# A change to a kernel

A Trainium2 kernel in Tile. Each change is traced through the code before it is run; then its result is given, and at the end why.

## The inputs

From the reference program:

~~~python
kernel_name = 'mk_macaron_d2_jaxref_r8_3ea459'
~~~

The reference program's inputs, by name, type and shape:

~~~text
L0_attn_hidden_states: float32 [4, 512, 256]
L0_attn_Wq: float32 [256, 256]
L0_attn_Wk: float32 [256, 256]
L0_attn_Wv: float32 [256, 256]
L0_attn_Wo: float32 [256, 256]
L0_ffn_wq_gate: int32 [704, 256]
L0_ffn_s_gate: float32 [704]
L0_ffn_wq_up: int32 [704, 256]
L0_ffn_s_up: float32 [704]
L0_ffn_wq_down: int32 [256, 704]
L0_ffn_s_down: float32 [256]
L1_attn_Wq: float32 [256, 256]
L1_attn_Wkv: float32 [256, 128]
L1_attn_Wo: float32 [256, 256]
L1_attn_bo: float32 [256]
L1_ffn_w1: float32 [704, 256]
L1_ffn_w2: float32 [704, 256]
L1_ffn_w3: float32 [256, 704]
~~~

## The kernel

This version passes the check below.

~~~python
import math
from contextlib import ExitStack
import numpy as np
import concourse.bass as bass
import concourse.tile as tile
from concourse import mybir
from concourse.masks import make_identity
from concourse._compat import with_exitstack
F32 = mybir.dt.float32
FR = mybir.dt.float32r
BF = mybir.dt.bfloat16
I32 = mybir.dt.int32
AF = mybir.ActivationFunctionType
ALU = mybir.AluOpType
AX = mybir.AxisListType
PSUM = bass.MemoryType.PSUM
NB = 4
T = 512
NC = 4
D = 256
HID = 704
NMT = 11
EPS_LN = 1e-5
EPS_Q = 1e-8
NEG = -1e30
VS = 17
def merge(main, side):
    out, j = [], 0
    for i, f in enumerate(main):
        out.append(f)
        want = (i + 1) * len(side) // len(main)
        while j < want:
            out.append(side[j])
            j += 1
    out.extend(side[j:])
    return out
@with_exitstack
def macaron(ctx, tc, x, gu0, wd0, s0, sd0, wa0, wq1, wk1, wv1, wo1, bo1, gu1, wd1,
            cs, krow, qrow, out):
    nc = tc.nc
    V, S, G, PE, SY = nc.vector, nc.scalar, nc.gpsimd, nc.tensor, nc.sync
    con = ctx.enter_context(tc.tile_pool(name="con", bufs=1))
    wrk = ctx.enter_context(tc.tile_pool(name="wrk", bufs=2))
    drp = ctx.enter_context(tc.tile_pool(name="drp", bufs=2, space=bass.MemoryType.DRAM))
    pmm = ctx.enter_context(tc.tile_pool(name="pmm", bufs=3, space=PSUM))
    psc = ctx.enter_context(tc.tile_pool(name="psc", bufs=2, space=PSUM))
    pov = ctx.enter_context(tc.tile_pool(name="pov", bufs=1, space=PSUM))
    X = [con.tile([128, NC, D], F32, name=f"X{b}") for b in range(NB)]
    def load_x(b):
        SY.dma_start(X[b], x[b].rearrange("(c p) d -> p c d", p=128))
    load_x(0)
    ident = con.tile([128, 128], F32, name="ident")
    make_identity(nc, ident)
    identb = con.tile([128, 128], BF, name="identb")
    V.tensor_copy(identb, ident)
    mask = con.tile([128, 128], BF, name="mask")
    G.memset(mask, 0.0)
    G.affine_select(mask, mask, pattern=[[-1, 128]], compare_op=ALU.is_ge, fill=NEG,
                    base=0, channel_multiplier=1)
    maskT = con.tile([128, 128], BF, name="maskT")
    G.memset(maskT, 0.0)
    G.affine_select(maskT, maskT, pattern=[[1, 128]], compare_op=ALU.is_ge, fill=NEG,
                    base=0, channel_multiplier=-1)
    ones = con.tile([128, 128], F32, name="ones")
    G.memset(ones, 1.0)
    pw = con.tile([128, NC], F32, name="pw")
    G.memset(pw, -0.5)
    GU = [con.tile([128, 2, NMT * 128], FR, name=f"GU{i}") for i in range(2)]
    WD = [con.tile([128, 6, D], FR, name=f"WD{i}") for i in range(2)]
    s0t = con.tile([128, 12], F32, name="s0t")
    sgh = con.tile([128, 6], F32, name="sgh")
    sgu = con.tile([128, 6], F32, name="sgu")
    sdt = con.tile([128, D], F32, name="sdt")
    def load_ffn0():
        S.dma_start(s0t, s0)
        S.dma_start(sdt, sd0.rearrange("(o d) -> o d", o=1).to_broadcast([128, D]))
        V.tensor_scalar(sgh, s0t[:, 0:6], 0.5, None, ALU.mult)
        V.tensor_tensor(sgu, s0t[:, 0:6], s0t[:, 6:12], ALU.mult)
        G.tensor_scalar(sdt, sdt, 0.25, None, ALU.mult)
        for k in range(2):
            w = wrk.tile([128, NMT * 128], I32, tag="P", name=f"gus{k}", bufs=3)
            (SY if k else S).dma_start(w, gu0[:, k])
            V.tensor_scalar(GU[0][:, k], w, -128.0, None, ALU.add)
        w = wrk.tile([128, 6, D], I32, tag="P", name="wds", bufs=3)
        S.dma_start(w, wd0)
        G.tensor_scalar(WD[0], w, -128.0, None, ALU.add)
    def load_ffn1():
        ws = []
        for k in range(2):
            w = wrk.tile([128, NMT * 128], F32, tag="P", name=f"gu1s{k}", bufs=3)
            SY.dma_start(w, gu1[:, k])
            ws.append(w)
        wd = wrk.tile([128, 6, D], F32, tag="P", name="wd1s", bufs=3)
        SY.dma_start(wd, wd1)
        ab = con.tile([128, 50], F32, name="absum")
        G.memset(ab, 0.0)
        for k in range(2):
            V.tensor_reduce(ab[:, k * 10:k * 10 + 10],
                            ws[k][:, 0:1280].rearrange("p (m c) -> p m c", c=128),
                            AX.X, ALU.add, apply_absolute_value=True)
            V.tensor_reduce(ab[:, 20 + 2 * k:22 + 2 * k],
                            ws[k][:, 1280:1408].rearrange("p (m c) -> p m c", c=64),
                            AX.X, ALU.add, apply_absolute_value=True)
        V.tensor_reduce(ab[:, 24:34], wd[:, 0:5].rearrange("p k (h c) -> p k h c", c=128),
                        AX.X, ALU.add, apply_absolute_value=True)
        V.tensor_reduce(ab[0:64, 34:36], wd[0:64, 5].rearrange("p (h c) -> p h c", c=128),
                        AX.X, ALU.add, apply_absolute_value=True)
        sm = con.tile([128, 4], F32, name="abs3")
        abr = ab[:, 0:24].rearrange("p (m two) -> p two m", two=2)
        V.tensor_reduce(sm[:, 0:2], abr, AX.X, ALU.add)
        V.tensor_reduce(sm[:, 2:3], ab[:, 24:36], AX.X, ALU.add)
        pg = pmm.tile([128, 512], F32, tag="mm", name="pgam")
        PE.matmul(pg[:, 0:3], ones, sm[:, 0:3], start=True, stop=True)
        thr = con.tile([128, 6], F32, name="thr")
        V.tensor_scalar(thr[:, 0:3], pg[:, 0:3], 1.0 / (HID * D), EPS_Q, ALU.mult, ALU.add)
        V.tensor_scalar(thr[:, 3:6], thr[:, 0:3], -0.5, None, ALU.mult)
        V.tensor_scalar(thr[:, 0:3], thr[:, 0:3], 0.5, None, ALU.mult)
        def quant(dst, src, i, nm):
            a = wrk.tile([128, 512], F32, tag="tmp", name=nm, bufs=5)
            shp = src.shape
            n = int(np.prod(shp[1:]))
            av = a[:, :n]
            if len(shp) == 3:
                av = av.rearrange("p (m c) -> p m c", c=shp[2])
            V.tensor_scalar(av, src, thr[:, 3 + i:4 + i], None, ALU.is_lt)
            V.scalar_tensor_tensor(dst, src, thr[:, i:i + 1], av, ALU.is_gt, ALU.subtract)
        for k in range(2):
            for i in range(2):
                for m0, m1 in ((0, 3), (3, 5)):
                    sl = ws[k][:, 0:1280].rearrange("p (m two c) -> p two m c", two=2, c=128)
                    dl = GU[1][:, k, 0:1280].rearrange("p (m two c) -> p two m c", two=2, c=128)
                    quant(dl[:, i, m0:m1], sl[:, i, m0:m1], i, f"qa{k}{i}{m0}")
                c0 = 1280 + 64 * i
                quant(GU[1][:, k, c0:c0 + 64], ws[k][:, c0:c0 + 64], i, f"qb{k}{i}")
        for j in range(3):
            quant(WD[1][:, 2 * j:2 * j + 2], wd[:, 2 * j:2 * j + 2], 2, f"qd{j}")
    def split(dst, src, nm):
        S.copy(dst[0], src)
        V.tensor_tensor(dst[1], src, dst[0].bitcast(F32), ALU.subtract)
    cst = con.tile([128, 2, T], F32, name="cst")
    bot = con.tile([128, D], F32, name="bot")
    WA = {}
    def load_attn0():
        S.dma_start(cst, cs)
        WA[0] = []
        for h in range(4):
            w = wrk.tile([128, 2, D], F32, tag="P", name=f"wa0s{h}", bufs=3)
            S.dma_start(w, wa0[:, h])
            d = con.tile([128, 2, 2, D], FR, tag=f"wa{h}", name=f"wa0{h}", bufs=1)
            split([d[:, i] for i in range(2)], w, f"a0{h}")
            WA[0].append(d)
    def load_attn1():
        SY.dma_start(bot, bo1.rearrange("(o d) -> o d", o=1).to_broadcast([128, D]))
        WA[1] = []
        for h, (src, n) in enumerate(((wq1, D), (wk1, 64), (wv1, 64), (wo1, D))):
            w = wrk.tile([128, 2, n], F32, tag="P", name=f"w1s{h}", bufs=3)
            SY.dma_start(w, src)
            d = con.tile([128, 2, 2, n], FR, tag=f"wa{h}", name=f"wa1{h}", bufs=1)
            split([d[:, i] for i in range(2)], w, f"a1{h}")
            WA[1].append(d)
    Qs = [con.tile([128, 8, T], BF, name=f"Qs{i}") for i in range(2)]
    Ks = [con.tile([128, 8, T], BF, name=f"Ks{i}") for i in range(2)]
    VA = [con.tile([128, NC, 16 * VS + 16], F32, name=f"VA{i}") for i in range(2)]
    for v in VA:
        G.memset(v, 0.0)
        G.memset(v[:, :, 0:16 * VS].rearrange("p c (h e) -> p c h e", e=VS)[:, :, :, 16:17], 1.0)
    def layernorm(b, tag):
        xh = wrk.tile([128, 2, T], FR, tag="xh", name=f"xh{tag}")
        xl = wrk.tile([128, 2, T], FR, tag="xl", name=f"xl{tag}")
        mv = wrk.tile([128, NC, 2], F32, tag="mv", name=f"mv{tag}")
        rs = wrk.tile([128, NC], F32, tag="rs", name=f"rs{tag}")
        xn = [None] * NC
        def stats():
            for c in range(NC):
                bs = wrk.tile([128, 6], F32, tag="bs", name=f"bs{tag}{c}", bufs=4)
                V.bn_stats(bs, X[b][:, c])
                V.bn_aggr(mv[:, c], bs)
            G.tensor_scalar(rs, mv[:, :, 1], EPS_LN, None, ALU.add)
            G.tensor_tensor(rs, rs, pw, ALU.pow)
        def norm():
            for c in range(NC):
                xn[c] = wrk.tile([128, D], F32, tag="xn", name=f"xn{tag}{c}", bufs=4)
                G.tensor_scalar(xn[c], X[b][:, c], mv[:, c, 0:1], rs[:, c:c + 1],
                                ALU.subtract, ALU.mult)
        def tr(k):
            def f():
                p = pmm.tile([128, T], F32, tag="mm", name=f"lt{tag}{k}")
                for c in range(NC):
                    PE.transpose(p[:, c * 128:(c + 1) * 128], xn[c][:, k * 128:(k + 1) * 128], ident)
                S.copy(xh[:, k], p)
                V.tensor_tensor(xl[:, k], p, xh[:, k].bitcast(F32), ALU.subtract)
            return f
        return [stats, norm, tr(0), tr(1)], xh, xl
    def ffn(L, b, tag, last=False):
        th, xh, xl = layernorm(b, tag)
        hh = wrk.tile([128, 5, T], FR, tag="hh", name=f"hh{tag}", bufs=1)
        hl = wrk.tile([128, 5, T], FR, tag="hl", name=f"hl{tag}", bufs=1)
        h5 = wrk.tile([128, T], FR, tag="h5", name=f"h5{tag}", bufs=1)
        def mtile(m):
            p = pmm.tile([128, T], F32, tag="mm", name=f"p{tag}_{m}")
            n = 0
            for xx in (xh, xl):
                for k in range(2):
                    PE.matmul(p, GU[L][:, k, m * 128:(m + 1) * 128], xx[:, k],
                              start=n == 0, stop=n == 3)
                    n += 1
            return p
        def act(i):
            def f():
                if i < 5:
                    pg = mtile(2 * i)
                    pu = mtile(2 * i + 1)
                    r = 128
                    g, u = pg, pu
                else:
                    p = mtile(10)
                    r = 64
                    g, u = p[0:64], p[64:128]
                t = wrk.tile([128, T], F32, tag="tmp", name=f"t{tag}_{i}", bufs=5)[0:r]
                h = wrk.tile([128, T], F32, tag="tmp", name=f"h{tag}_{i}", bufs=5)[0:r]
                if L == 0:
                    a = wrk.tile([128, T], F32, tag="tmp", name=f"a{tag}_{i}", bufs=5)[0:r]
                    S.activation(t, g, AF.Tanh, scale=sgh[0:r, i:i + 1])
                    V.scalar_tensor_tensor(a, t, 1.0, g, ALU.add, ALU.mult)
                    V.scalar_tensor_tensor(h, a, sgu[0:r, i:i + 1], u, ALU.mult, ALU.mult)
                else:
                    S.activation(t, g, AF.Tanh, scale=0.5)
                    V.scalar_tensor_tensor(h, t, 1.0, u, ALU.add, ALU.mult)
                if i < 5:
                    S.copy(hh[:, i], h)
                    G.tensor_tensor(hl[:, i], h, hh[:, i].bitcast(F32), ALU.subtract)
                else:
                    S.copy(h5[0:64], h)
                    V.tensor_tensor(h5[64:128], h, h5[0:64].bitcast(F32), ALU.subtract)
            return f
        def down(c2):
            def f():
                p = pmm.tile([128, 2, D], F32, tag="mm", name=f"d{tag}_{c2}")
                for cc in range(2):
                    c = 2 * c2 + cc
                    ts = slice(c * 128, (c + 1) * 128)
                    lst = [(hh[:, i, ts], i) for i in range(5)] + [(hl[:, i, ts], i) for i in range(5)]
                    lst.append((h5[:, ts], 5))
                    for n, (l, i) in enumerate(lst):
                        PE.matmul(p[:, cc], l, WD[L][:, i], start=n == 0, stop=n == 10)
                xv = X[b][:, 2 * c2:2 * c2 + 2]
                if L == 0:
                    t = wrk.tile([128, 2, D], F32, tag="tmp", name=f"dt{tag}_{c2}", bufs=5)
                    V.tensor_tensor(t, p, sdt.unsqueeze(1).to_broadcast([128, 2, D]), ALU.mult)
                    G.tensor_tensor(xv, xv, t, ALU.add)
                else:
                    V.scalar_tensor_tensor(xv, p, 0.25, xv, ALU.mult, ALU.add)
                if last:
                    SY.dma_start(out[b, 256 * c2:256 * c2 + 256].rearrange("(c p) d -> p c d", p=128), xv)
            return f
        return th + [act(i) for i in (5, 0, 1, 2, 3, 4)] + [down(0), down(1)]
    def attn(L, b, tag):
        th, xh, xl = layernorm(b, tag)
        va = VA[b % 2]
        mr = 96 if L == 0 else 105
        Wq, Wk, Wv, Wo = [[w[:, i] for i in range(2)] for w in WA[L]]
        NV, nvh = (D, 16) if L == 0 else (64, 4)
        def proj(W, m0, M, nm):
            p = pmm.tile([128, T], F32, tag="mm", name=nm)
            n = 0
            for i, xx in ((0, xh), (1, xh), (0, xl)):
                for k in range(2):
                    PE.matmul(p[0:M], W[i][:, k, m0:m0 + M], xx[:, k], start=n == 0, stop=n == 5)
                    n += 1
            return p[0:M]
        def tmp(nm):
            return wrk.tile([128, T], F32, tag="tmp", name=nm + tag, bufs=5)
        def parts(src, dr, nm):
            M = src.shape[0]
            pt = wrk.tile([128, 3, T], BF, tag="tb", name=nm + tag, bufs=3)[0:M]
            r = tmp(nm + "r")[0:M]
            S.copy(pt[:, 0], src)
            V.tensor_tensor(r, src, pt[:, 0], ALU.subtract)
            S.copy(pt[:, 1], r)
            G.tensor_tensor(pt[:, 2], r, pt[:, 1], ALU.subtract)
            SY.dma_start(dr.rearrange("i d h t -> (d h) i t"), pt)
        def fill(dst, dr, nh, which):
            for h0 in range(0, nh, 8):
                n = min(8, nh)
                for blk, i in enumerate({"q": (0, 0, 1, 0, 2, 1), "k": (0, 1, 0, 2, 0, 1)}[which]):
                    SY.dma_start(dst[h0 // 8][blk * 16:blk * 16 + 16, 0:n], dr[i, :, h0:h0 + n])
        def dram(nh, nm):
            return drp.tile([3, 16, nh, T], BF, tag=f"dr{nm}{nh}", name=f"dr{nm}{tag}")
        def rope(W, dst, which):
            def f():
                pa = proj(W, 0, 128, f"pa{which}{tag}")
                pb = proj(W, 128, 128, f"pb{which}{tag}")
                t1, t2, t3, t4 = [tmp(f"r{which}{i}") for i in range(4)]
                cos, sin = cst[:, 0], cst[:, 1]
                V.tensor_tensor(t1, pa, cos, ALU.mult)
                V.tensor_tensor(t4, pa, sin, ALU.mult)
                V.tensor_tensor(t2, pb, sin, ALU.mult)
                V.tensor_tensor(t3, pb, cos, ALU.mult)
                G.tensor_tensor(t1, t1, t2, ALU.subtract)
                G.tensor_tensor(t3, t3, t4, ALU.add)
                dr = dram(16, which)
                parts(t1, dr[:, 0:8], f"ra{which}")
                parts(t3, dr[:, 8:16], f"rc{which}")
                fill(dst, dr, 16, which)
            return f
        def q1():
            dr = dram(16, "q")
            for j in range(2):
                parts(proj(Wq, j * 128, 128, f"pq{j}{tag}"), dr[:, 8 * j:8 * j + 8], f"q{j}")
            fill(Qs, dr, 16, "q")
        def k1():
            dr = dram(4, "k")
            parts(proj(Wk, 0, 64, f"pk{tag}"), dr, "k")
            fill(Ks, dr, 4, "k")
        def kconst():
            for i in range(2):
                if L == 0:
                    G.dma_start(Ks[i][96:98], krow[6:8].unsqueeze(1).to_broadcast([2, 8, T]))
                else:
                    if i == 0:
                        G.dma_start(Ks[0][96:107, 0:4], krow.unsqueeze(1).to_broadcast([11, 4, T]))
                    G.dma_start(Qs[i][96:105], qrow[:, 8 * i:8 * i + 8])
        def vproj(c2):
            def f():
                p = pmm.tile([128, 2, NV], F32, tag="mm", name=f"pv{c2}{tag}")
                for cc in range(2):
                    ts = slice((2 * c2 + cc) * 128, (2 * c2 + cc + 1) * 128)
                    n = 0
                    for i, xx in ((0, xh), (1, xh), (0, xl)):
                        for k in range(2):
                            PE.matmul(p[:, cc], xx[:, k, ts], Wv[i][:, k], start=n == 0, stop=n == 5)
                            n += 1
                dv = va[:, 2 * c2:2 * c2 + 2, 0:nvh * VS].rearrange("p c (h e) -> p c h e", e=VS)
                S.copy(dv[:, :, :, 0:16], p.rearrange("p c (h e) -> p c h e", e=16))
            return f
        def kst(h):
            return (Ks[h // 8], h % 8) if L == 0 else (Ks[0], h % 4)
        def pass1(g):
            half, p0 = g // 2, 4 * (g % 2)
            mx = wrk.tile([128, 4, NC], F32, tag="mx", name=f"mx{g}{tag}")
            def unit(c, hs, N):
                def f():
                    p = psc.tile([128, 2 * T], F32, tag="s", name=f"s1_{g}{c}{hs[0]}{tag}")
                    st = N if len(hs) == 4 else T
                    for i, h in enumerate(hs):
                        kt, ki = kst(4 * g + h)
                        PE.matmul(p[:, i * st:i * st + N], Qs[half][0:mr, p0 + h, c * 128:(c + 1) * 128],
                                  kt[0:mr, ki, 0:N], start=True, stop=False)
                        PE.matmul(p[:, i * st + N - 128:i * st + N], identb, mask, start=False, stop=True)
                    n = len(hs)
                    V.tensor_reduce(mx[:, hs[0]:hs[0] + n, c],
                                    p[:, 0:n * st].rearrange("p (a n) -> p a n", n=st)[:, :, 0:N],
                                    AX.X, ALU.max, negate=True)
                return f
            def fin():
                mh = wrk.tile([128, 2, 4, NC], BF, tag="mh", name=f"mh{g}{tag}")
                V.tensor_copy(mh[:, 0], mx)
                V.tensor_tensor(mh[:, 1], mx, mh[:, 0], ALU.subtract)
                pt = pmm.tile([128, T], BF, tag="mm", name=f"mt{g}{tag}")
                PE.transpose(pt[0:32, 0:128], mh.rearrange("p l h c -> p (l h c)"), identb)
                mt = wrk.tile([32, 128], BF, tag="mt", name=f"mts{g}{tag}")
                V.tensor_copy(mt, pt[0:32, 0:128])
                SY.dma_start(Qs[half][mr:mr + 2, p0:p0 + 4], mt)
            us = [unit(0, (0, 1, 2, 3), 128), unit(1, (0, 1, 2, 3), 256)]
            for c in (2, 3):
                us += [unit(c, (0, 1), 128 * (c + 1)), unit(c, (2, 3), 128 * (c + 1))]
            return us + [fin]
        ctxt = wrk.tile([128, NC, D], F32, tag="ctx", name=f"ctx{tag}", bufs=1)
        def pass2(g):
            half, p0 = g // 2, 4 * (g % 2)
            nr = mr + 2
            o = [None]
            def unit(kc):
                def f():
                    N = T - 128 * kc
                    P = wrk.tile([128, 4 * T], F32, tag="P", name=f"P{g}{kc}{tag}", bufs=3)
                    P = P[:, 0:4 * N].rearrange("p (h n) -> p h n", h=4)
                    st = T if kc < 2 else N
                    for hs in (((0, 1), (2, 3)) if kc < 2 else ((0, 1, 2, 3),)):
                        p = psc.tile([128, 2 * T], F32, tag="s", name=f"s2_{g}{kc}{hs[0]}{tag}")
                        for i, h in enumerate(hs):
                            kt, ki = kst(4 * g + h)
                            PE.matmul(p[:, i * st:i * st + N], kt[0:nr, ki, kc * 128:(kc + 1) * 128],
                                      Qs[half][0:nr, p0 + h, kc * 128:T], start=True, stop=False)
                            PE.matmul(p[:, i * st:i * st + 128], identb, maskT, start=False, stop=True)
                        n = len(hs)
                        S.activation(P[:, hs[0]:hs[0] + n],
                                     p[:, 0:n * st].rearrange("p (a n) -> p a n", n=st)[:, :, 0:N],
                                     AF.Exp, scale=0.25)
                    if kc == 0:
                        o[0] = pov.tile([128, T], F32, tag="o", name=f"o{g}{tag}")
                    for h in range(4):
                        hv = 4 * g + h if L == 0 else h
                        PE.matmul(o[0][32 * h:32 * h + 32, kc * 128:T],
                                  va[:, kc, hv * VS:hv * VS + 32], P[:, h],
                                  start=kc == 0, stop=kc == 3)
                return f
            def fin():
                oT = wrk.tile([128, T], F32, tag="oT", name=f"oT{g}{tag}", bufs=1)
                S.copy(oT, o[0])
                pt = pmm.tile([128, NC, 4, 32], F32, tag="mm", name=f"ot{g}{tag}")
                for c in range(NC):
                    PE.transpose(pt[:, c].rearrange("p i e -> p (i e)"), oT[:, c * 128:(c + 1) * 128], ident)
                ri = wrk.tile([128, NC, 4, 1], F32, tag="ri", name=f"ri{g}{tag}")
                V.reciprocal(ri, pt[:, :, :, 16:17])
                V.tensor_tensor(ctxt[:, :, 64 * g:64 * g + 64].rearrange("p c (i e) -> p c i e", e=16),
                                pt[:, :, :, 0:16], ri.to_broadcast([128, NC, 4, 16]), ALU.mult)
            return [unit(kc) for kc in range(NC)] + [fin]
        ch = wrk.tile([128, 2, T], FR, tag="xh", name=f"ch{tag}")
        cl = wrk.tile([128, 2, T], FR, tag="xl", name=f"cl{tag}")
        def ctr(k):
            def f():
                p = pmm.tile([128, T], F32, tag="mm", name=f"ct{k}{tag}")
                for c in range(NC):
                    PE.transpose(p[:, c * 128:(c + 1) * 128], ctxt[:, c, k * 128:(k + 1) * 128], ident)
                S.copy(ch[:, k], p)
                V.tensor_tensor(cl[:, k], p, ch[:, k].bitcast(F32), ALU.subtract)
            return f
        def oproj(c2):
            def f():
                p = pmm.tile([128, 2, D], F32, tag="mm", name=f"po{c2}{tag}")
                for cc in range(2):
                    ts = slice((2 * c2 + cc) * 128, (2 * c2 + cc + 1) * 128)
                    n = 0
                    for i, xx in ((0, ch), (1, ch), (0, cl)):
                        for k in range(2):
                            PE.matmul(p[:, cc], xx[:, k, ts], Wo[i][:, k], start=n == 0, stop=n == 5)
                            n += 1
                xv = X[b][:, 2 * c2:2 * c2 + 2]
                if L == 1:
                    G.tensor_tensor(xv, xv, bot.unsqueeze(1).to_broadcast([128, 2, D]), ALU.add)
                V.tensor_tensor(xv, xv, p, ALU.add)
            return f
        pre = list(th)
        if b == 0:
            pre.append(kconst)
        if L == 0:
            pre += [rope(Wq, Qs, "q"), rope(Wk, Ks, "k")]
        else:
            pre += [q1, k1]
        pre += [vproj(0), vproj(1)]
        seq = pre + pass1(0)
        for g in range(4):
            seq += merge(pass2(g), pass1(g + 1) if g < 3 else [])
            if g % 2:
                seq.append(ctr(g // 2))
        return seq + [oproj(0), oproj(1)]
    load_ffn0()
    for b in range(1, NB):
        load_x(b)
    def run(lst):
        for f in lst:
            f()
    def F(L, b, s):
        return ffn(L, b, f"f{L}{s}{b}", last=(L == 1 and s == 1))
    def A(L, b):
        return attn(L, b, f"a{L}{b}")
    run(F(0, 0, 0))
    load_attn0()
    load_ffn1()
    slots = [
        (lambda: A(0, 0), lambda: F(0, 1, 0)),
        (lambda: A(0, 1), lambda: F(0, 2, 0) + F(0, 0, 1)),
        (lambda: A(0, 2), lambda: F(0, 3, 0) + F(1, 0, 0) + F(0, 1, 1)),
        (lambda: A(0, 3), lambda: F(1, 1, 0) + F(0, 2, 1)),
        (lambda: A(1, 0), lambda: F(1, 2, 0) + F(0, 3, 1)),
        (lambda: A(1, 1), lambda: F(1, 3, 0) + F(1, 0, 1)),
        (lambda: A(1, 2), lambda: F(1, 1, 1)),
        (lambda: A(1, 3), lambda: F(1, 2, 1)),
    ]
    for i, (a, f) in enumerate(slots):
        if i == 4:
            load_attn1()
        run(merge(a(), f()))
    run(F(1, 3, 1))
def _chunks(w, k):
    return np.ascontiguousarray(w.reshape(k, 128, w.shape[1]).transpose(1, 0, 2))
def _gate_up(wg, wu):
    g, u = wg.T, wu.T
    cols = []
    for i in range(5):
        cols += [g[:, 128 * i:128 * i + 128], u[:, 128 * i:128 * i + 128]]
    cols += [g[:, 640:704], u[:, 640:704]]
    return _chunks(np.concatenate(cols, axis=1), 2)
def _down(wd):
    w = wd.T
    return _chunks(np.concatenate([w, w[640:704]], axis=0), 6)
def _parts(v):
    out = []
    v = v.astype(np.float32).astype(np.float64)
    for _ in range(3):
        m, e = np.frexp(v)
        out.append(np.ldexp(np.rint(m * 256.0) / 256.0, e).astype(np.float32))
        v = v - out[-1]
    return out
def kernel(**inputs):
    import concourse.bacc as _bacc
    from concourse.bass_utils import run_bass_kernel_spmd as _run
    I = {k: np.asarray(v) for k, v in inputs.items()}
    wg, wu, wd = I["L0_ffn_wq_gate"], I["L0_ffn_wq_up"], I["L0_ffn_wq_down"]
    s0 = np.zeros((128, 12), np.float32)
    for i, s in enumerate((I["L0_ffn_s_gate"], I["L0_ffn_s_up"])):
        for m in range(6):
            v = s[128 * m:128 * m + 128]
            s0[:len(v), 6 * i + m] = v
    perm = np.array([h * 16 + e for e in range(16) for h in range(16)])
    kperm = np.array([g * 16 + e for e in range(16) for g in range(4)])
    wa0 = np.stack([
        _chunks(I["L0_attn_Wq"].T[:, perm], 2),
        _chunks(I["L0_attn_Wk"].T[:, perm], 2),
        _chunks(I["L0_attn_Wv"].T, 2),
        _chunks(I["L0_attn_Wo"].T, 2)], axis=1)
    wkv = I["L1_attn_Wkv"]
    wq1, wo1 = _chunks(I["L1_attn_Wq"][:, perm], 2), _chunks(I["L1_attn_Wo"], 2)
    wk1, wv1 = _chunks(wkv[:, kperm], 2), _chunks(wkv[:, 64:], 2)
    half = np.arange(0, 16, 2, dtype=np.float32) / np.float32(16)
    inv = (np.float32(1.0) / np.power(np.float32(10000.0), half)).astype(np.float32)
    fr = np.arange(T, dtype=np.float32)[None, :] * inv[:, None]
    cs = np.stack([np.repeat(np.cos(fr), 16, axis=0), np.repeat(np.sin(fr), 16, axis=0)], axis=1).astype(np.float32)
    start = 2.0 ** (-2.0 ** (-(np.log2(16) - 3.0)))
    slopes = np.array([start ** (i + 1) for i in range(16)], np.float32)
    pos = np.arange(T, dtype=np.float32)
    one = np.ones(T, np.float32)
    hi, lo = (pos >= 256).astype(np.float32), pos % 256
    krow = np.stack([hi, hi, hi, lo, lo, lo, one, one, one, one, one])
    s4 = 4.0 * slopes[:, None].astype(np.float64) * np.ones((1, T))
    qrow = np.stack(_parts(256.0 * s4) + _parts(s4) + _parts(-s4 * pos))
    ins = {
        "x": I["L0_attn_hidden_states"],
        "gu0": _gate_up(wg, wu), "wd0": _down(wd), "s0": s0, "sd0": I["L0_ffn_s_down"],
        "wa0": wa0, "wq1": wq1, "wk1": wk1, "wv1": wv1, "wo1": wo1, "bo1": I["L1_attn_bo"],
        "gu1": _gate_up(I["L1_ffn_w1"], I["L1_ffn_w2"]), "wd1": _down(I["L1_ffn_w3"]),
        "cs": cs, "krow": krow, "qrow": qrow,
    }
    nc = _bacc.Bacc("TRN2", target_bir_lowering=False, num_devices=1)
    arrays, args = {}, []
    for name, a in ins.items():
        a = np.ascontiguousarray(a)
        arrays[f"in_{name}_dram"] = a
        args.append(nc.dram_tensor(f"in_{name}_dram", a.shape, mybir.dt.from_np(a.dtype),
                                   kind="ExternalInput").ap())
    args.append(nc.dram_tensor("out_0_dram", (NB, T, D), F32, kind="ExternalOutput").ap())
    with tile.TileContext(nc) as tc:
        macaron(tc, *args)
    r = _run(nc, [arrays], core_ids=[0])
    return r.results[0]["out_0_dram"]
~~~

## The check

Each version is built for the chip and then run in the instruction-level simulator with its race detector on. The run must end, and the outputs must be finite and agree with the reference within bounds. A version can fail by a data race, a semaphore race, a deadlock, NaN or inf, wrong values, a read of memory that it has not written, or a refusal by the build. The simulator fills memory that was never written with NaN and refuses most reads of bytes that still belong to an earlier tile. Tile gives a tile its slot at its first write; tiles of one tag take their slots in the order in which the code first writes them, while other ready work may be reordered; a deadlock over slots is found when the kernel is built. The race detector takes semaphore waits and drains, with what follows from them, as order. Queue order serves between TensorE's matmuls and transposes, except in the row-tile case below; on another engine it does not order a compute instruction's write after an earlier compute instruction's read, whatever the distance. It also counts as data races, when nothing orders them, two engines on one PSUM bank and 32-partition quadrant, reads included; two matmuls from different row tiles of one tiling mode into one bank and quadrant; and two Pool instructions in which different Q7 cores both read or both write the same 16 partitions, the cores being counted from each operand's start partition. A wait on an engine's compute instruction covers its earlier compute instructions. Most reads of SBUF or PSUM bytes last written under another tensor's name are refused, padding included.

## Change 1, to the kernel above

~~~diff
--- before.py
+++ after.py
@@ -164,13 +164,12 @@
     for v in VA:
         G.memset(v, 0.0)
         G.memset(v[:, :, 0:16 * VS].rearrange("p c (h e) -> p c h e", e=VS)[:, :, :, 16:17], 1.0)
-    def layernorm(b, tag):
-        xh = wrk.tile([128, 2, T], FR, tag="xh", name=f"xh{tag}")
-        xl = wrk.tile([128, 2, T], FR, tag="xl", name=f"xl{tag}")
-        mv = wrk.tile([128, NC, 2], F32, tag="mv", name=f"mv{tag}")
-        rs = wrk.tile([128, NC], F32, tag="rs", name=f"rs{tag}")
+    def layernorm(b, tag, xt, nb):
+        o = {}
         xn = [None] * NC
         def stats():
+            o["mv"] = mv = wrk.tile([128, NC, 2], F32, tag="mv", name=f"mv{tag}")
+            o["rs"] = rs = wrk.tile([128, NC], F32, tag="rs", name=f"rs{tag}")
             for c in range(NC):
                 bs = wrk.tile([128, 6], F32, tag="bs", name=f"bs{tag}{c}", bufs=4)
                 V.bn_stats(bs, X[b][:, c])
@@ -178,28 +177,36 @@
             G.tensor_scalar(rs, mv[:, :, 1], EPS_LN, None, ALU.add)
             G.tensor_tensor(rs, rs, pw, ALU.pow)
         def norm():
+            mv, rs = o["mv"], o["rs"]
             for c in range(NC):
                 xn[c] = wrk.tile([128, D], F32, tag="xn", name=f"xn{tag}{c}", bufs=4)
-                G.tensor_scalar(xn[c], X[b][:, c], mv[:, c, 0:1], rs[:, c:c + 1],
+                V.tensor_scalar(xn[c], X[b][:, c], mv[:, c, 0:1], rs[:, c:c + 1],
                                 ALU.subtract, ALU.mult)
         def tr(k):
             def f():
+                if k == 0:
+                    o["h"] = wrk.tile([128, 2, T], FR, tag=xt + "h", name=f"xh{tag}", bufs=nb)
+                    o["l"] = wrk.tile([128, 2, T], FR, tag=xt + "l", name=f"xl{tag}", bufs=nb)
+                xh, xl = o["h"], o["l"]
                 p = pmm.tile([128, T], F32, tag="mm", name=f"lt{tag}{k}")
                 for c in range(NC):
                     PE.transpose(p[:, c * 128:(c + 1) * 128], xn[c][:, k * 128:(k + 1) * 128], ident)
                 S.copy(xh[:, k], p)
                 V.tensor_tensor(xl[:, k], p, xh[:, k].bitcast(F32), ALU.subtract)
             return f
-        return [stats, norm, tr(0), tr(1)], xh, xl
+        def all_():
+            stats()
+            norm()
+            tr(0)()
+            tr(1)()
+        return [all_], o
     def ffn(L, b, tag, last=False):
-        th, xh, xl = layernorm(b, tag)
-        hh = wrk.tile([128, 5, T], FR, tag="hh", name=f"hh{tag}", bufs=1)
-        hl = wrk.tile([128, 5, T], FR, tag="hl", name=f"hl{tag}", bufs=1)
-        h5 = wrk.tile([128, T], FR, tag="h5", name=f"h5{tag}", bufs=1)
+        th, xo = layernorm(b, tag, "xf", 1)
+        ho = {}
         def mtile(m):
             p = pmm.tile([128, T], F32, tag="mm", name=f"p{tag}_{m}")
             n = 0
-            for xx in (xh, xl):
+            for xx in (xo["h"], xo["l"]):
                 for k in range(2):
                     PE.matmul(p, GU[L][:, k, m * 128:(m + 1) * 128], xx[:, k],
                               start=n == 0, stop=n == 3)
@@ -207,6 +214,11 @@
             return p
         def act(i):
             def f():
+                if not ho:
+                    ho["h"] = wrk.tile([128, 5, T], FR, tag="hh", name=f"hh{tag}", bufs=1)
+                    ho["l"] = wrk.tile([128, 5, T], FR, tag="hl", name=f"hl{tag}", bufs=1)
+                    ho["5"] = wrk.tile([128, T], FR, tag="h5", name=f"h5{tag}", bufs=1)
+                hh, hl, h5 = ho["h"], ho["l"], ho["5"]
                 if i < 5:
                     pg = mtile(2 * i)
                     pu = mtile(2 * i + 1)
@@ -235,6 +247,7 @@
             return f
         def down(c2):
             def f():
+                hh, hl, h5 = ho["h"], ho["l"], ho["5"]
                 p = pmm.tile([128, 2, D], F32, tag="mm", name=f"d{tag}_{c2}")
                 for cc in range(2):
                     c = 2 * c2 + cc
@@ -255,7 +268,7 @@
             return f
         return th + [act(i) for i in (5, 0, 1, 2, 3, 4)] + [down(0), down(1)]
     def attn(L, b, tag):
-        th, xh, xl = layernorm(b, tag)
+        th, xo = layernorm(b, tag, "xa", 1)
         va = VA[b % 2]
         mr = 96 if L == 0 else 105
         Wq, Wk, Wv, Wo = [[w[:, i] for i in range(2)] for w in WA[L]]
@@ -263,7 +276,7 @@
         def proj(W, m0, M, nm):
             p = pmm.tile([128, T], F32, tag="mm", name=nm)
             n = 0
-            for i, xx in ((0, xh), (1, xh), (0, xl)):
+            for i, xx in ((0, xo["h"]), (1, xo["h"]), (0, xo["l"])):
                 for k in range(2):
                     PE.matmul(p[0:M], W[i][:, k, m0:m0 + M], xx[:, k], start=n == 0, stop=n == 5)
                     n += 1
@@ -279,14 +292,23 @@
             S.copy(pt[:, 1], r)
             G.tensor_tensor(pt[:, 2], r, pt[:, 1], ALU.subtract)
             SY.dma_start(dr.rearrange("i d h t -> (d h) i t"), pt)
-        def fill(dst, dr, nh, which):
-            for h0 in range(0, nh, 8):
-                n = min(8, nh)
-                for blk, i in enumerate({"q": (0, 0, 1, 0, 2, 1), "k": (0, 1, 0, 2, 0, 1)}[which]):
-                    SY.dma_start(dst[h0 // 8][blk * 16:blk * 16 + 16, 0:n], dr[i, :, h0:h0 + n])
+        def fill(dst, dr, half, n, which):
+            for blk, i in enumerate({"q": (0, 0, 1, 0, 2, 1), "k": (0, 1, 0, 2, 0, 1)}[which]):
+                SY.dma_start(dst[half][blk * 16:blk * 16 + 16, 0:n], dr[i, :, 8 * half:8 * half + n])
         def dram(nh, nm):
             return drp.tile([3, 16, nh, T], BF, tag=f"dr{nm}{nh}", name=f"dr{nm}{tag}")
-        def rope(W, dst, which):
+        drs = {}
+        def fills(half):
+            def f():
+                if b == 0:
+                    kconst(half)
+                fill(Qs, drs["q"], half, 8, "q")
+                if L == 0:
+                    fill(Ks, drs["k"], half, 8, "k")
+                elif half == 0:
+                    fill([Ks[b % 2]], drs["k"], 0, 4, "k")
+            return f
+        def rope(W, which):
             def f():
                 pa = proj(W, 0, 128, f"pa{which}{tag}")
                 pb = proj(W, 128, 128, f"pb{which}{tag}")
@@ -301,32 +323,30 @@
                 dr = dram(16, which)
                 parts(t1, dr[:, 0:8], f"ra{which}")
                 parts(t3, dr[:, 8:16], f"rc{which}")
-                fill(dst, dr, 16, which)
+                drs[which] = dr
             return f
         def q1():
             dr = dram(16, "q")
             for j in range(2):
                 parts(proj(Wq, j * 128, 128, f"pq{j}{tag}"), dr[:, 8 * j:8 * j + 8], f"q{j}")
-            fill(Qs, dr, 16, "q")
+            drs["q"] = dr
         def k1():
             dr = dram(4, "k")
             parts(proj(Wk, 0, 64, f"pk{tag}"), dr, "k")
-            fill(Ks, dr, 4, "k")
-        def kconst():
-            for i in range(2):
-                if L == 0:
-                    G.dma_start(Ks[i][96:98], krow[6:8].unsqueeze(1).to_broadcast([2, 8, T]))
-                else:
-                    if i == 0:
-                        G.dma_start(Ks[0][96:107, 0:4], krow.unsqueeze(1).to_broadcast([11, 4, T]))
-                    G.dma_start(Qs[i][96:105], qrow[:, 8 * i:8 * i + 8])
+            drs["k"] = dr
+        def kconst(i):
+            if L == 0:
+                G.dma_start(Ks[i][96:98], krow[6:8].unsqueeze(1).to_broadcast([2, 8, T]))
+            else:
+                G.dma_start(Ks[i][96:107, 0:4], krow.unsqueeze(1).to_broadcast([11, 4, T]))
+                G.dma_start(Qs[i][96:105], qrow[:, 8 * i:8 * i + 8])
         def vproj(c2):
             def f():
                 p = pmm.tile([128, 2, NV], F32, tag="mm", name=f"pv{c2}{tag}")
                 for cc in range(2):
                     ts = slice((2 * c2 + cc) * 128, (2 * c2 + cc + 1) * 128)
                     n = 0
-                    for i, xx in ((0, xh), (1, xh), (0, xl)):
+                    for i, xx in ((0, xo["h"]), (1, xo["h"]), (0, xo["l"])):
                         for k in range(2):
                             PE.matmul(p[:, cc], xx[:, k, ts], Wv[i][:, k], start=n == 0, stop=n == 5)
                             n += 1
@@ -334,12 +354,15 @@
                 S.copy(dv[:, :, :, 0:16], p.rearrange("p c (h e) -> p c h e", e=16))
             return f
         def kst(h):
-            return (Ks[h // 8], h % 8) if L == 0 else (Ks[0], h % 4)
+            return (Ks[h // 8], h % 8) if L == 0 else (Ks[b % 2], h % 4)
         def pass1(g):
             half, p0 = g // 2, 4 * (g % 2)
-            mx = wrk.tile([128, 4, NC], F32, tag="mx", name=f"mx{g}{tag}")
+            mo = {}
             def unit(c, hs, N):
                 def f():
+                    if c == 0:
+                        mo[0] = wrk.tile([128, 4, NC], F32, tag="mx", name=f"mx{g}{tag}")
+                    mx = mo[0]
                     p = psc.tile([128, 2 * T], F32, tag="s", name=f"s1_{g}{c}{hs[0]}{tag}")
                     st = N if len(hs) == 4 else T
                     for i, h in enumerate(hs):
@@ -353,6 +376,7 @@
                                     AX.X, ALU.max, negate=True)
                 return f
             def fin():
+                mx = mo[0]
                 mh = wrk.tile([128, 2, 4, NC], BF, tag="mh", name=f"mh{g}{tag}")
                 V.tensor_copy(mh[:, 0], mx)
                 V.tensor_tensor(mh[:, 1], mx, mh[:, 0], ALU.subtract)
@@ -365,7 +389,7 @@
             for c in (2, 3):
                 us += [unit(c, (0, 1), 128 * (c + 1)), unit(c, (2, 3), 128 * (c + 1))]
             return us + [fin]
-        ctxt = wrk.tile([128, NC, D], F32, tag="ctx", name=f"ctx{tag}", bufs=1)
+        co = {}
         def pass2(g):
             half, p0 = g // 2, 4 * (g % 2)
             nr = mr + 2
@@ -396,6 +420,9 @@
                                   start=kc == 0, stop=kc == 3)
                 return f
             def fin():
+                if g == 0:
+                    co["c"] = wrk.tile([128, NC, D], F32, tag="ctx", name=f"ctx{tag}", bufs=1)
+                ctxt = co["c"]
                 oT = wrk.tile([128, T], F32, tag="oT", name=f"oT{g}{tag}", bufs=1)
                 S.copy(oT, o[0])
                 pt = pmm.tile([128, NC, 4, 32], F32, tag="mm", name=f"ot{g}{tag}")
@@ -406,10 +433,12 @@
                 V.tensor_tensor(ctxt[:, :, 64 * g:64 * g + 64].rearrange("p c (i e) -> p c i e", e=16),
                                 pt[:, :, :, 0:16], ri.to_broadcast([128, NC, 4, 16]), ALU.mult)
             return [unit(kc) for kc in range(NC)] + [fin]
-        ch = wrk.tile([128, 2, T], FR, tag="xh", name=f"ch{tag}")
-        cl = wrk.tile([128, 2, T], FR, tag="xl", name=f"cl{tag}")
         def ctr(k):
             def f():
+                if k == 0:
+                    co["h"] = wrk.tile([128, 2, T], FR, tag="xah", name=f"ch{tag}", bufs=1)
+                    co["l"] = wrk.tile([128, 2, T], FR, tag="xal", name=f"cl{tag}", bufs=1)
+                ctxt, ch, cl = co["c"], co["h"], co["l"]
                 p = pmm.tile([128, T], F32, tag="mm", name=f"ct{k}{tag}")
                 for c in range(NC):
                     PE.transpose(p[:, c * 128:(c + 1) * 128], ctxt[:, c, k * 128:(k + 1) * 128], ident)
@@ -422,7 +451,7 @@
                 for cc in range(2):
                     ts = slice((2 * c2 + cc) * 128, (2 * c2 + cc + 1) * 128)
                     n = 0
-                    for i, xx in ((0, ch), (1, ch), (0, cl)):
+                    for i, xx in ((0, co["h"]), (1, co["h"]), (0, co["l"])):
                         for k in range(2):
                             PE.matmul(p[:, cc], xx[:, k, ts], Wo[i][:, k], start=n == 0, stop=n == 5)
                             n += 1
@@ -432,19 +461,13 @@
                 V.tensor_tensor(xv, xv, p, ALU.add)
             return f
         pre = list(th)
-        if b == 0:
-            pre.append(kconst)
         if L == 0:
-            pre += [rope(Wq, Qs, "q"), rope(Wk, Ks, "k")]
+            pre += [rope(Wq, "q"), rope(Wk, "k")]
         else:
             pre += [q1, k1]
         pre += [vproj(0), vproj(1)]
-        seq = pre + pass1(0)
-        for g in range(4):
-            seq += merge(pass2(g), pass1(g + 1) if g < 3 else [])
-            if g % 2:
-                seq.append(ctr(g // 2))
-        return seq + [oproj(0), oproj(1)]
+        return dict(pre=pre, fills=fills, pass1=pass1, pass2=pass2,
+                    post=[[], [], [], [ctr(0), ctr(1), oproj(0), oproj(1)]])
     load_ffn0()
     for b in range(1, NB):
         load_x(b)
@@ -457,21 +480,44 @@
         return attn(L, b, f"a{L}{b}")
     run(F(0, 0, 0))
     load_attn0()
+    order = [(0, b) for b in range(NB)] + [(1, b) for b in range(NB)]
+    side = [
+        lambda: F(0, 2, 0),
+        lambda: F(0, 3, 0) + F(0, 0, 1),
+        lambda: F(1, 0, 0) + F(0, 1, 1),
+        lambda: F(1, 1, 0) + F(0, 2, 1),
+        lambda: F(1, 2, 0) + F(0, 3, 1),
+        lambda: F(1, 3, 0) + F(1, 0, 1),
+        lambda: F(1, 1, 1),
+        lambda: F(1, 2, 1),
+    ]
+    cur = A(0, 0)
+    run(merge(cur["pre"], F(0, 1, 0)))
+    cur["fills"](0)()
+    cur["fills"](1)()
     load_ffn1()
-    slots = [
-        (lambda: A(0, 0), lambda: F(0, 1, 0)),
-        (lambda: A(0, 1), lambda: F(0, 2, 0) + F(0, 0, 1)),
-        (lambda: A(0, 2), lambda: F(0, 3, 0) + F(1, 0, 0) + F(0, 1, 1)),
-        (lambda: A(0, 3), lambda: F(1, 1, 0) + F(0, 2, 1)),
-        (lambda: A(1, 0), lambda: F(1, 2, 0) + F(0, 3, 1)),
-        (lambda: A(1, 1), lambda: F(1, 3, 0) + F(1, 0, 1)),
-        (lambda: A(1, 2), lambda: F(1, 1, 1)),
-        (lambda: A(1, 3), lambda: F(1, 2, 1)),
-    ]
-    for i, (a, f) in enumerate(slots):
-        if i == 4:
+    run(cur["pass1"](0))
+    for n in range(8):
+        L, b = order[n]
+        nxt = None
+        if n == 3:
             load_attn1()
-        run(merge(a(), f()))
+        if n < 7:
+            nxt = A(*order[n + 1])
+        main, pre = [], []
+        for g in range(4):
+            p1 = cur["pass1"](g + 1) if g < 3 else (nxt["pass1"](0) if nxt else [])
+            seq = merge(cur["pass2"](g), p1) + cur["post"][g]
+            if g < 2 and nxt:
+                h = len(nxt["pre"]) // 2
+                seq = merge(seq, nxt["pre"][:h] if g == 0 else nxt["pre"][h:])
+            if g == 1 and nxt:
+                seq.append(nxt["fills"](0))
+            if g == 3 and nxt:
+                seq.append(nxt["fills"](1))
+            main += seq
+        run(merge(main, side[n]()))
+        cur = nxt
     run(F(1, 3, 1))
 def _chunks(w, k):
     return np.ascontiguousarray(w.reshape(k, 128, w.shape[1]).transpose(1, 0, 2))
@@ -540,7 +586,7 @@
         args.append(nc.dram_tensor(f"in_{name}_dram", a.shape, mybir.dt.from_np(a.dtype),
                                    kind="ExternalInput").ap())
     args.append(nc.dram_tensor("out_0_dram", (NB, T, D), F32, kind="ExternalOutput").ap())
-    with tile.TileContext(nc) as tc:
+    with tile.TileContext(nc, schedule_with_timeline_sim=True) as tc:
         macaron(tc, *args)
     r = _run(nc, [arrays], core_ids=[0])
     return r.results[0]["out_0_dram"]
~~~

### Trace

**Step 1. Inventory, in diff order.**
- `layernorm`: tiles are now created inside closures. Tags become `xfh/xfl` or `xah/xal`, bufs 1. `norm` moves from `G` to `V`. The four stages become one `all_`.
- `ffn`: `hh/hl/h5` are created at the first `act`; x comes from `xo`.
- `attn`: `fill` works per half. `fills(half)` is split from `rope/q1/k1`, and `drs` carries the DRAM tiles. `kconst(i)` is per half and writes both `Ks`. L1 uses `Ks[b % 2]`.
- `mx`, `ctxt`, `ch`, `cl` are created late; `ch/cl` use `xah/xal`.
- The return is a dict, with ctr and oproj in `post[3]`.
- Driver: a software pipeline. The next block's `pre` runs in g=0,1, its `fills` at the ends of g=1 and g=3, and its `pass1(0)` in g=3. `load_ffn1` comes after the first fills, `load_attn1` at n=3.
- `TileContext(..., schedule_with_timeline_sim=True)`.

**Step 2. Space.** The old `xh`, `xl` used 2 slots each of 4 KiB, so 16 KiB. The new four tags have one slot each, again 16 KiB. PSUM stays at pmm 3 + psc 2×2 + pov 1 = 8 banks. No growth.

**Step 3. `V.tensor_scalar(xn[c], X[b][:, c], mv[:, c, 0:1], rs[:, c:c + 1], ...)`.** Both pointer scalars are fp32, as two pointer scalars in one Vector instruction must be; all operands are SBUF, starting at partition 0. `rs` comes from GpSimd, and Tile supplies that semaphore. `o["mv"]` is set in `stats`, which `all_` calls first. Legal.

**Step 4. Does one slot for `xah` produce a cycle between next-block x and current `ch`?** At n=0: A(0,1)'s `xh` is first written in g=0, after A(0,0)'s last `vproj`. Its readers are `rope` q in g=0, then `rope` k, `vproj(0)`, `vproj(1)` in g=1 (`pre` has 5 entries, h=2). `ch` of A(0,0) is written in `post[3]`, after all of them. The following `xh`, A(0,2)'s, is written at n=1 after `oproj` has read `ch`. Every holder's reads precede the next first write in code, so the chain is acyclic. The `xf`, `hh`, `hl`, `h5` chains hold one ffn at a time, since side lists are concatenated in sequence.

**Step 5. Do `fills` overwrite `Qs`/`Ks` still in use?** `fills(0)` of n+1 is appended after g=1. Half 0 is used by current groups 0 and 1, whose `pass2` are already emitted; `pass1(2)` reads half 1. `fills(1)` comes after `pass2(3)`. Next `pass1(0)` in g=3 needs only half 0, and `pass1(2)` comes in the next trip's g=1. For L1, b=1 fills `Ks[1]` while b=0 reads `Ks[0]`; b=2 then takes `Ks[0]` during b=1. At n=3, A(1,0)'s `fills(0)` writes `Ks[0]` while A(0,3) reads `Ks[1]` for groups 2 and 3. Tile orders the overlaps in code order, and code order is right.

**Step 6. Are constant rows there before reading?** L0: `kconst(0)` and `kconst(1)` put ones in `Ks[i][96:98]`, before the first `pass1`. `Qs` rows 96:98 come from `fin`. L1: mr=105. `kconst(0)` and `kconst(1)` at b=0 write `Ks[i][96:107, 0:4]` and `Qs[i][96:105]`. `Ks[1]` has those rows at the end of n=3; b=1 first reads them in g=3 of n=4. Later fills touch only rows 0:96. Rows 105:107 of `Qs` come from `fin` before `pass2`. No unwritten row is read.

**Step 7. VA.** Next `vproj` writes `VA[(b+1)%2]` while the current block reads the other. The L3-to-L1 boundary is b=3 with VA[1] against b=0 with VA[0]. Separate buffers.

**Step 8. Residual order on X.** A(0,1) `pre` at n=0 follows F(0,1,0). A(0,2) at n=1 follows side[0]; A(0,3) at n=2 follows side[1]. A(1,0) at n=3 needs F(0,0,1) (side[1]) and F(1,0,0) (side[2]). A(1,1) at n=4 needs F(0,1,1) (side[2]) and F(1,1,0) (side[3]). A(1,2) needs sides 3 and 4, A(1,3) sides 4 and 5. F(0,3,1) in side[4] follows A(0,3) at n=3; F(1,2,1) in side[7] follows n=6; F(1,3,1) is last. All sequences match the reference order.

**Step 9. Does `load_attn1()` at n=3 replace weights still needed?** A(0,3) was built at n=2, so its `Wo` still names `wa03`. Its `oproj` is emitted in `post[3]` of n=3, later than the copy into `wa13` (tag `wa3`, bufs 1). The first three tags are clear: A(0,3)'s `pre` finished in n=2, so `wa00`..`wa02` have no reads left. `wa13` cannot take its slot until `oproj` of A(0,3) is done, so no early overwrite occurs.

**Step 10. Is that delay a cycle?** The staging tile `w1s3` (tag `P`, bufs 3) stays live until the delayed `split`. A(0,3)'s `pass2` also uses `P`, one tile per unit, each freed by its own matmuls. Two slots remain, and slots are taken from a free pool, so sixteen units can pass through two. `w1s3` has its first write before those P tiles, needing no later event. Outside `split`, `wa13` is read first by A(1,0)'s `oproj` at n=4. The blocked `S.copy` must be passed by other ScalarE work (the `Exp` of `pass2`); ready work may be reordered, and that copy is not ready. A strict rotation of slots, or strict code order on ScalarE, would close a cycle. The printed lines do not show either.

**Step 11. Other tags.** `load_ffn1` holds all three `P` slots, but its quantization needs only `tmp` and `mm`, and frees them before `pass2`. A(n)'s `drq16` copy is last read by its `fills(1)`, before trip n. `mx` is made at c=0, the first unit of each pass1. `ctxt` is made at g=0's `fin` and read by `ctr` before the next block's g=0 `fin`. `drs["q"]`, `drs["k"]` are set in `pre`, ahead of `fills`. At n=7, `nxt` is None, every use is guarded, and `pass1` for g=3 is an empty list.

**Step 12. `schedule_with_timeline_sim=True`.** This alters how Tile picks order. Its definition is left out, so nothing rests on it beyond possible reordering, which dependencies cover.

**Step 13. Weighing.** Values, rows and buffer parity all close. The riskiest new access is the `wa13` write ahead of A(0,3)'s `oproj`: a wrong order is excluded by the release of `wa03`, and a deadlock by the two remaining `P` slots from the free pool. If anything fails, a slot deadlock found at build is the likeliest. The forecast is that the version passes.

Verdict before the run: it passes the check (chance of passing: 72 in 100).

### Result

The version passed the check.

## Why change 1 passed

A near version deadlocked:

~~~text
DeadlockException: Deadlock detected!
Tile xnf0010_394 (needed by I-395, InstTensorScalarPtr from kernel.py::183) is waiting for a slot of tag 'xn' of pool 'wrk' (bufs=4); all of that tag's slots are held by xna000_386, xna001_388, xna002_390, xna003_392.
If the tiles on a line above must be live at the same time, raise bufs= for their tag or give some of them another tag.
  line 587, in kernel: with tile.TileContext(nc) as tc:
~~~

From that version to this one (the hunks that bear on the fault; 9 others are left out):

~~~diff
--- before.py
+++ after.py
@@ -195,7 +195,12 @@
                 V.tensor_tensor(xl[:, k], p, xh[:, k].bitcast(F32), ALU.subtract)
             return f
-        return [stats, norm, tr(0), tr(1)], o
+        def all_():
+            stats()
+            norm()
+            tr(0)()
+            tr(1)()
+        return [all_], o
     def ffn(L, b, tag, last=False):
-        th, xo = layernorm(b, tag)
+        th, xo = layernorm(b, tag, "xf", 1)
         ho = {}
         def mtile(m):
@@ -489,5 +494,4 @@
     cur = A(0, 0)
     run(merge(cur["pre"], F(0, 1, 0)))
-    cur["const"]()
     cur["fills"](0)()
     cur["fills"](1)()
@@ -585,5 +587,5 @@
                                    kind="ExternalInput").ap())
     args.append(nc.dram_tensor("out_0_dram", (NB, T, D), F32, kind="ExternalOutput").ap())
-    with tile.TileContext(nc) as tc:
+    with tile.TileContext(nc, schedule_with_timeline_sim=True) as tc:
         macaron(tc, *args)
     r = _run(nc, [arrays], core_ids=[0])
~~~

The easiest place to break was two layernorms sharing the four `xn` slots in `run(merge(cur["pre"], F(0, 1, 0)))`.

In the near version the attention list had 8 entries and the ffn list 12. `want = (i + 1) * len(side) // len(main)` gives 1, then 3. The order was therefore stats A, stats F, norm A, norm F, `tr(0)` F, and only then `tr(0)` A. The message matches: `xnf0010_394` waits while `xna000_386` to `xna003_392` hold all four slots. Those slots free only after A's transposes, both `tr(0)` and `tr(1)`. A's first `mm` tile comes behind F's in code order, and F's needs `xnf0010`. That last link is likely, since the message does not print it. The deciding rule is the check's: tiles of one tag are first written in code order.

`return [all_], o` makes each layernorm one entry, so no merge can come between `norm` and `tr(1)`. The lists are now 5 and 9 long, and A's `all_` ends before F's begins.

The scheduler flag on `TileContext` changed too; no run separates it. In the starting kernel, spacing protected the split stages: side entries were sparse enough that F's `norm` came after A's `tr(1)`.

On a chip. No chip run of this version is shown, and a pass in the simulator leaves that open.

The trace in hindsight. The forecast was right, but no step examines the slots of `xn` or why `all_` is atomic, which is the risk the near version hit. Step 4 tests the x, `ch` and hidden tiles, and step 11 the other tags, without it.

Step 7 is false in "The L3-to-L1 boundary": there is no layer 3; it is layer 0 to layer 1, at b=3 to b=0. Its buffer parity holds. Step 3 is false where it says that two pointer scalars must be fp32: the Trainium skill's page "VectorE: DVE Perf Modes" asks only that the two share a dtype, which these do, so the step's conclusion stands.

Steps 5 and 6 do close the new per-half `fills` and the constant rows by code order. Step 10 left open whether slot rotation or ScalarE order would close a cycle around `w1s3`; the pass settles that none did here. Step 12 left the definition of the scheduler flag open.

To carry over. When two lists of steps are merged and share a pool tag, write out the merged order and check that every holder's last reader comes before any step that waits for its slot; making the write-to-last-read span one entry closes this.
